# A change to a kernel

A Trainium2 kernel in raw Bass. Each change is traced through the code before it is run; then its result is given, and at the end why.

## The inputs

From the reference program:

~~~python
kernel_name = 'mk_adj_preln_d4_adj_r2_1d2a18'
~~~

The reference program's inputs, by name, type and shape:

~~~text
x: float32 [16, 512, 128]
adj: float32 [512, 512]
L0_gnn_alpha_train: float32 [512]
L0_gnn_w: float32 [128, 128]
L0_gnn_d: float32 [128]
L0_gnn_fc_in_w: float32 [128, 128]
L0_gnn_fc_in_b: float32 [128]
L1_gnn_W: float32 [128, 128]
L1_gnn_a: float32 [256, 1]
L2_gnn_W_lin: float32 [128, 128]
L2_gnn_W_val: float32 [128, 128]
L2_gnn_a: float32 [4, 32]
L2_gnn_W_out: float32 [128, 128]
L2_gnn_src: int32 [256]
L2_gnn_dst: int32 [256]
L3_gnn_Wc: float32 [128, 128]
L3_gnn_bc: float32 [128]
L3_gnn_g1: float32 [128]
L3_gnn_be1: float32 [128]
L3_gnn_Wq: float32 [128, 128]
L3_gnn_Wk: float32 [128, 128]
L3_gnn_Wv: float32 [128, 128]
L3_gnn_Wo: float32 [128, 128]
L3_gnn_bo: float32 [128]
L3_gnn_g2: float32 [128]
L3_gnn_be2: float32 [128]
L3_gnn_W1: float32 [128, 256]
L3_gnn_b1: float32 [256]
L3_gnn_W2: float32 [256, 128]
L3_gnn_b2: float32 [128]
L3_gnn_g3: float32 [128]
L3_gnn_be3: float32 [128]
~~~

## The kernel

This version passes the check below. Parts that the changes do not touch are left out, as marked.

~~~python
from contextlib import ExitStack
from math import comb
import concourse.bass as bass
from concourse import mybir
F32 = mybir.dt.float32
R32 = mybir.dt.float32r
I32 = mybir.dt.int32
BF16 = mybir.dt.bfloat16
ALU = mybir.AluOpType
ACT = mybir.ActivationFunctionType
AX = mybir.AxisListType.X
B, N, D = 16, 512, 128
P = 128
NT = N // P
H = 4
HD = D // H
# ... lines 17 to 22 left out
HB = B // 2
# ... lines 24 to 28 left out
QK_SCALE = float(HD) ** -0.5
MASKED = -1.0e9
NAMES = ["x", "adj", "alpha", "w", "d", "fcw", "fcb", "W1g", "ag", "Wlin", "Wval", "aL2", "Wout", "src", "dst",
         "Wc", "bc", "g1", "be1", "Wq", "Wk", "Wv", "Wo", "bo", "g2", "be2", "W1", "b1", "W2", "b2", "g3", "be3"]
ROWS = ["fcb", "bc", "g1", "be1", "bo", "g2", "be2", "b2", "g3", "be3"]
def need(eng, sem, value):
    if isinstance(value, int) and value <= 0:
        return
    eng.wait_ge(sem, value)
class Shared(dict):
    __getattr__ = dict.__getitem__
def build(nc, t_in, out):
    ctx = ExitStack()
    with ctx:
        def sb(name, shape, dt=F32, c=None):
            return (c or ctx).enter_context(nc.sbuf_tensor(name, shape, dt))
        sems, part = {}, ["start"]
        def sem(name):
            if name not in sems:
                sems[name] = nc.alloc_semaphore(f"{name}_{part[0]}")
            return sems[name]
        bank = [ctx.enter_context(nc.psum_tensor(f"bank{i}", [P, 512], F32)) for i in range(8)]
        x1_dram = nc.dram_tensor("x_after_l0", (B, N, D), F32, kind="Internal").ap()
        x3_dram = nc.dram_tensor("x_after_l2", (B, N, D), F32, kind="Internal").ap()
        res_dram = nc.dram_tensor("attn_residual", (B, N, D), F32, kind="Internal").ap()
        v_dram = nc.dram_tensor("values", (B, N, D), F32, kind="Internal").ap()
        def nodes1(ap, b):
            return ap[bass.ds(b, 1)].rearrange("o (t p) d -> p (o t) d", p=P)
        ident = sb("ident", [P, P])
        ones = sb("ones", [P, P])
        lap_hi = sb("lap_hi", [P, NT, N], R32)
        lap_lo = sb("lap_lo", [P, NT, N], R32)
        mask_gat = sb("mask_gat", [P, NT, N], BF16)
        mask_att = sb("mask_att", [P, NT, N], BF16)
        edge_pick = sb("edge_pick", [P, NT, 2 * E])
        src_rows = sb("src_rows", [P, ET, N])
# ... lines 65 to 76 left out
        head_a = sb("head_a", [P, H, P])
        head_a4 = sb("head_a4", [P, H])
        def row4(name, c=NT):
            return row[name].unsqueeze(1).broadcast_to([P, c, D])
        k = Shared(t_in=t_in, out=out, bank=bank, sem=sem, nodes1=nodes1, row=row, row4=row4, W=W, W1=W1, W2=W2,
                   x1_dram=x1_dram, x3_dram=x3_dram, res_dram=res_dram, v_dram=v_dram, rowv=rowv, b1c=b1c,
                   ident=ident, ones=ones, neg_half=neg_half, lap_hi=lap_hi, lap_lo=lap_lo, mask_gat=mask_gat,
                   mask_att=mask_att, edge_pick=edge_pick, src_rows=src_rows, seg_bias=seg_bias,
                   same_src=same_src, logA=logA, gat_a=gat_a, gat_a2b=gat_a2b, head_a=head_a, head_a4=head_a4)
        one = ExitStack()
        with one:
            def s1(name, shape, dt=F32):
                return sb(name, shape, dt, one)
            adj = s1("adj", [P, NT, N])
            PT_hi = s1("PT_hi", [P, NT, N], R32)
            PT_lo = s1("PT_lo", [P, NT, N], R32)
            G = s1("G", [P, STEPS + 1, D])
            x0T = s1("x0T", [P, B, N])
# ... lines 95 to 109 left out
def wait_alone(eng, semaphore, value, passed):
    need(eng, semaphore, value)
    if not isinstance(value, int):
        eng.sem_inc(passed)
def x0_steps(nc, k):
    sem, xin, z, stats, mv, rs = k.sem, k.xin, k.z, k.stats, k.mv, k.rs
    def load(sp, u, use, b):
        need(sp, sem(f"l0_normed{u}"), use * NT)
# ... lines 118 to 132 left out
    def normalise(dve, u, use):
        dve.wait_ge(sem(f"l0_rstd{u}"), use + 1)
        need(dve, sem(f"l0_turned{u}"), use)
        for t in range(NT):
            nc.vector.tensor_scalar(z[u][:, t, :], xin[u][:, t, :], mv[:, u, t, 0:1], rs[:, u, 1, t:t + 1],
                                    ALU.subtract, ALU.mult).then_inc(sem(f"l0_normed{u}"), 1)
    def turn(pe, u, use, dst):
        pe.wait_ge(sem(f"l0_normed{u}"), (use + 1) * NT)
        for t in range(NT):
            mm = nc.tensor.transpose(dst[:, t * P:(t + 1) * P], z[u][:, t, :], k.ident[:])
# ... lines 143 to 148 left out
def build_tables(nc, k):
    t_in, bank, sem, W, row = k.t_in, k.bank, k.sem, k.W, k.row
    with ExitStack() as c:
        def sb(name, shape, dt=F32):
            return c.enter_context(nc.sbuf_tensor(name, shape, dt))
        asym = sb("asym", [P, NT, N])
        adjT = sb("adjT", [P, NT, N])
# ... lines 156 to 158 left out
        S = [sb(f"S{i}", [P, NT, N], R32) for i in range(2)]
        sqr = sb("sqr", [P, NT * N])
# ... lines 161 to 177 left out
        node_row = sb("node_row", [P, N])
        node_col = sb("node_col", [P, NT])
        pick_s = sb("pick_s", [P, NT, E])
        dst_rows = sb("dst_rows", [P, ET, N])
        a0e = sb("a0e", [P, ET])
        logAb = sb("logAb", [P, ET, P])
        junk = sb("junk", [P, ET, N])
# ... lines 185 to 211 left out
        late_loads = [
# ... lines 213 to 215 left out
            (k.b1c[:], t_in["b1"].rearrange("(k p) -> p k", p=P)),
# ... lines 217 to 230 left out
        def _(pool):
            nc.gpsimd.memset(k.ones[:], 1.0).then_inc(sem("zeroed"), 1)
            nc.gpsimd.memset(k.ident[:], 0.0).then_inc(sem("zeroed"), 1)
# ... lines 234 to 238 left out
            nc.gpsimd.affine_select(out=k.ident[:], in_=k.ident[:], compare_op=ALU.not_equal, fill=1.0, base=0,
                                    pattern=[[-1, P]], channel_multiplier=1).then_inc(sem("ident_ready"), 1)
            nc.gpsimd.iota(node_row[:], [[1, N]], base=0, channel_multiplier=0,
# ... lines 242 to 245 left out
            nc.gpsimd.tensor_scalar(k.mask_gat[:], k.adj[:], 0.0, -BIG, ALU.is_equal, ALU.mult
                                    ).then_inc(sem("masks"), 1)
            nc.gpsimd.tensor_scalar(k.mask_att[:], k.adj[:], 0.0, MASKED / QK_SCALE, ALU.is_le, ALU.mult
# ... lines 249 to 270 left out
        def _(act):
            def square_sum(q):
# ... lines 273 to 275 left out
                need(act, sem("norm_part"), q)
# ... lines 277 to 287 left out
            nc.scalar.copy(S[0][:], asym[:]).then_inc(sem("scaled_act"), 1)
            for q in range(SQUARINGS):
# ... lines 290 to 293 left out
                if q == 3:
                    act.wait_ge(sem("PT"), NT)
                    nc.scalar.copy(k.PT_hi[:], PT).then_inc(sem("P_hi"), 1)
            act.wait_ge(sem("lap"), 2 * NT)
            nc.scalar.copy(k.lap_hi[:], lap[:]).then_inc(sem("lap_hi"), 1)
# ... lines 299 to 302 left out
        def _(dve):
# ... lines 304 to 310 left out
            def scale(q):
                dve.wait_ge(sem("norm_sum"), q + 1)
                nc.vector.reciprocal(nrm[:, q:q + 1], bank[1][:, q:q + 1]).then_inc(sem("nrm"), 1)
                dve.wait_ge(sem("nrm"), q + 1)
                for t in (0, 2):
                    dve.wait_ge(sem("square"), NT * q + t + 1)
                    nc.vector.tensor_scalar(S[(q + 1) % 2][:, t, :], bank[4 + t][:], nrm[:, q:q + 1], None,
                                            ALU.mult).then_inc(sem("scaled_dve"), 1)
            def step_weights():
# ... lines 320 to 324 left out
                nc.vector.reciprocal(sg[:, 2, :], sg[:, 1, :]).then_inc(sem("sig"), 1)
                dve.wait_ge(sem("sig"), 2)
                nc.vector.tensor_scalar(sg[:, 3, :], sg[:, 2, :], DT / 2, None, ALU.mult).then_inc(sem("sig"), 1)
                nc.vector.tensor_scalar(dclip[:], dcol[:], 0.0, 1.0, ALU.max, ALU.min).then_inc(sem("dclip"), 1)
                nc.vector.tensor_scalar(fcb_b[:], k.ones[:], fcb_col[:], None, ALU.mult).then_inc(sem("fcb_wide"), 1)
# ... lines 330 to 332 left out
                nc.vector.tensor_scalar(wTd[:], bank[0][:, 0:P], dclip[:], None, ALU.mult).then_inc(sem("wT"), 1)
# ... lines 334 to 339 left out
                for t in range(NT):
                    nc.vector.tensor_scalar(P_row[:, t, :], k.adj[:, t, :], sg[:, 3, t:t + 1], None, ALU.mult
                                            ).then_inc(sem("p_row"), 1)
                    nc.vector.tensor_scalar(diag[:, t, :], k.ident[:], sg[:, 3, t:t + 1], None, ALU.mult
# ... lines 344 to 352 left out
            def r_first():
                dve.wait_ge(sem("w_eff"), 1)
                nc.vector.tensor_scalar(Rp[:, 1, :], bank[0][:, 0:P], DT, None, ALU.mult
                                        ).then_inc(sem("R_half"), 1)
                nc.vector.tensor_copy(Rp[:, 0, :], k.ident[:]).then_inc(sem("R_half"), 1)
                dve.wait_ge(sem("R_half"), 2)
                nc.vector.scalar_tensor_tensor(Rp[:, 1, :], k.ident[:], 1.0 - DT, Rp[:, 1, :], ALU.mult,
# ... lines 360 to 372 left out
            def bias_levels():
                dve.wait_ge(sem("edge_loaded"), 16 * len(edge_loads))
                nc.vector.tensor_copy(k.gb[:, 0, :], row["fcb"]).then_inc(sem("gb"), 1)
                for q in range(2):
                    dve.wait_ge(sem("bR_product"), q + 1)
                    for m in range(4):
                        i = 1 + 4 * q + m
                        nc.vector.tensor_scalar(k.gb[:, i, :], bank[2 - 2 * q][:, m * D:(m + 1) * D],
                                                float(comb(STEPS, i)), None, ALU.mult).then_inc(sem("gb"), 1)
            def polynomial_start():
                dve.wait_ge(sem("FR"), 3)
                for i in range(STEPS + 1):
                    nc.vector.tensor_scalar(k.G[:, i, :], FR[:, i, :], float(comb(STEPS, i)), None,
                                            ALU.mult).then_inc(sem("G_sum"), 1)
                dve.wait_ge(sem("R_power"), 4)
            def polynomial(first, end):
                for m in range(first, end):
                    dve.wait_ge(sem("G_sum"), STEPS + 1 + sum(STEPS - i for i in range(m)))
                    for i in range(m + 1, STEPS + 1):
                        nc.vector.scalar_tensor_tensor(k.G[:, i, :], Rp[:, m, :], DT * comb(STEPS - i + m, STEPS - i),
                                                       k.G[:, i, :], ALU.mult, ALU.add).then_inc(sem("G_sum"), 1)
# ... lines 394 to 401 left out
            def attention_vectors():
                for q in range(2):
                    nc.vector.tensor_tensor_reduce(junk2[:, q, :], W["W1g"][:], a_rows[:, q, :], 1.0, 0.0, ALU.mult,
                                                   ALU.add, k.gat_a[:, q:q + 1]).then_inc(sem("gat_a"), 1)
                dve.wait_ge(sem("gat_a"), 2)
                nc.vector.tensor_scalar(k.gat_a2b[:], k.ones[:], k.gat_a[:, 1:2], None, ALU.mult
                                        ).then_inc(sem("gat_a"), 1)
                for h in range(H):
                    r = slice(HD * h, HD * h + HD)
                    nc.vector.tensor_copy(k.head_a4[r, h:h + 1], acol[r, :]).then_inc(sem("head_a"), 1)
                    nc.vector.tensor_scalar(k.head_a[r, h, :], k.ones[r, :], acol[r, :], None, ALU.mult
                                            ).then_inc(sem("head_a"), 1)
            def edge_weights():
                dve.wait_ge(sem("rows"), 3 * ET)
                for e in range(ET):
                    dve.wait_ge(sem("adj_picked"), e + 1)
                    nc.vector.tensor_tensor_reduce(junk[:, e, :], bank[2 + e][:], dst_rows[:, e, :], 1.0, 0.0,
                                                   ALU.mult, ALU.add, a0e[:, e:e + 1]
                                                   ).then_inc(sem("edge_weight"), 1)
                nc.vector.tensor_scalar(k.seg_bias[:], k.same_src[:], BIG, -BIG, ALU.mult, ALU.add
# ... lines 422 to 460 left out
            for q in range(2):
                nc.vector.tensor_tensor_reduce(junk2[:, 2 + q, 0:NT], vec[:, 1, :], vec[:, 1 - q, :], 1.0, 0.0,
                                               ALU.mult, ALU.add, dots[:, q:q + 1]).then_inc(sem("dots"), 1)
            dve.wait_ge(sem("dot_sums"), 1)
            nc.vector.reciprocal(lam[:, 0:1], bank[1][:, 65:66]).then_inc(sem("lam"), 1)
            dve.wait_ge(sem("lam"), 1)
            nc.vector.tensor_tensor(lam[:, 1:2], lam[:, 0:1], bank[1][:, 64:65], ALU.mult).then_inc(sem("lam"), 1)
            dve.wait_ge(sem("lam"), 2)
            nc.vector.tensor_scalar(lam[:, 2:3], lam[:, 1:2], 0.5, 1e-8, ALU.mult, ALU.add).then_inc(sem("lam"), 1)
            dve.wait_ge(sem("lam"), 3)
            nc.vector.reciprocal(lam[:, 3:4], lam[:, 2:3]).then_inc(sem("lam"), 1)
            dve.wait_ge(sem("lam"), 4)
            nc.vector.tensor_scalar(two_lam[:], lam[:, 3:4], 2.0, None, ALU.mult).then_inc(sem("lam"), 1)
            dve.wait_ge(sem("lam"), 5)
            for s in range(NT):
                nc.vector.tensor_scalar(lap[:, s, :], adjT[:, s, :], two_lam[:], None, ALU.mult
                                        ).then_inc(sem("lap"), 1)
            dve.wait_ge(sem("lap"), NT)
            for s in range(NT):
                diagonal = lap[:, s, s * P:(s + 1) * P]
                nc.vector.tensor_tensor(diagonal, diagonal, k.ident[:], ALU.subtract).then_inc(sem("lap"), 1)
            edge_weights()
            dve.wait_ge(sem("log_edge"), 1)
            for e in range(ET):
                nc.vector.tensor_scalar(logAb[:, e, :], k.ones[:], k.logA[:, e:e + 1], None, ALU.mult
# ... lines 486 to 495 left out
        def _(pe):
# ... lines 497 to 511 left out
            def turn_weights():
                pe.wait_ge(sem("step_loaded"), 16 * len(step_loads))
                for i, n in enumerate(["w", "Wlin", "Wval", "Wout"]):
                    nc.tensor.transpose(bank[0][:, i * P:(i + 1) * P], raw[n][:], k.ident[:]
                                        ).then_inc(sem("weights_turned"), 1)
                nc.tensor.transpose(bank[3][:, 0:P], raw["fcw"][:], k.ident[:]).then_inc(sem("fc_turned"), 1)
            def turn_p(half):
                pe.wait_ge(sem("p_row"), 3 * NT)
                need(pe, sem("PT"), 2 * half)
                for s in (2 * half, 2 * half + 1):
                    for t in range(NT):
                        mm = nc.tensor.transpose(bank[2 + s % 2][:, t * P:(t + 1) * P],
                                                 P_row[:, t, s * P:(s + 1) * P], k.ident[:])
# ... lines 525 to 557 left out
            for s in range(NT):
                for t in range(NT):
                    mm = nc.tensor.transpose(bank[4 + s][:, t * P:(t + 1) * P], k.adj[:, t, s * P:(s + 1) * P],
                                             k.ident[:])
# ... lines 562 to 595 left out
            for e in range(ET):
                mm = nc.tensor.matmul(bank[0][:, e * P:(e + 1) * P], logAb[:, e, :], k.ident[:], start=True, stop=True)
            mm.then_inc(sem("log_row"), 1)
def build_layer0(nc, k):
    t_in, bank, sem, x0T = k.t_in, k.bank, k.sem, k.x0T
    LEVELS = STEPS + 1
    PAIRS = HB // 2
    with ExitStack() as c:
        def sb(name, shape, dt=F32):
            return c.enter_context(nc.sbuf_tensor(name, shape, dt))
# ... lines 606 to 615 left out
        def _(sp):
            with sp.Fori(0, HB) as b:
                x0.load(sp, 0, b + PAIRS, b + HB)
            for half in range(2):
                for ch in range(NC):
                    for t in range(NT):
                        need(sp, sem(f"l0_stored{t}"), (half * NC + ch) * 16)
# ... lines 623 to 636 left out
        def _(act):
            def level(lev, half):
                for ch in range(NC):
                    act.wait_ge(sem(f"l0_level{ch}"), half * LEVELS * NT + lev * NT + NT)
                    for t in range(NT):
                        act.wait_ge(sem(f"l0_sum{ch}"), half * STEPS * NT + lev * NT + t + 1)
                        nc.scalar.copy(Z_hi[:, t, ch * CB * D:(ch + 1) * CB * D], zs[:, ch, t, :]
# ... lines 644 to 650 left out
        def _(dve):
            def sums(lev, half, ch):
                sl = slice(ch * CB * D, (ch + 1) * CB * D)
                for t in range(NT):
                    dve.wait_ge(sem(f"l0_level{ch}"), half * LEVELS * NT + lev * NT + t + 1)
                    nc.vector.tensor_tensor(zs[:, ch, t, :].rearrange("p (b d) -> p b d", d=D),
                                            bank[ch * NT + t][:].rearrange("p (b d) -> p b d", d=D),
                                            k.gb[:, bass.ds(lev, 1), :].broadcast_to([P, CB, D]),
# ... lines 659 to 663 left out
            def end(half):
                for ch in range(NC):
                    for t in range(NT):
                        dve.wait_ge(sem(f"l0_level{ch}"), (half + 1) * LEVELS * NT - NT + t + 1)
                        nc.vector.tensor_tensor(zs[:, ch, t, :].rearrange("p (b d) -> p b d", d=D),
                                                bank[ch * NT + t][:].rearrange("p (b d) -> p b d", d=D),
                                                k.gb[:, LEVELS - 1:LEVELS, :].broadcast_to([P, CB, D]),
# ... lines 671 to 709 left out
                        pe.wait_ge(sem(f"l0_Zlo{ch}"), half * STEPS * NT + lev * NT)
                        for t in range(NT):
                            if half == 0 and ch == 1 and t == 0:
                                pe.wait_ge(sem("l0_sum1"), lev * NT)
                                x0.turn(pe, 0, lev + PAIRS - 1, bank[-1])
                            elif half == 0 and ch == 1 and t == NT - 1:
                                pe.wait_ge(sem("l0_x00"), lev + PAIRS)
                            p_times(ch, t)
                            x0_times(half, ch, t, k.G[:, bass.ds(lev, 1), :].rearrange("p o d -> p (o d)"), False)
STAGES = ["gat", "edge", "cheb", "att", "ffn"]
LAG = {s: i for i, s in enumerate(STAGES)}
TILES = H * NT
RING_T, RING_E = 3, 4
TAIL = {f"tail{j}": j for j in range(TILES, TILES + 3)}
SCHEDULE = [
    (-1, "gat", "load_x"), (-1, "ffn", "tail16"),
# ... lines 726 to 731 stand in the diff
    (4, "cheb", "cheb_res"), (4, "cheb", "cheb_prop"), (4, "gat", "gat_turn"), (4, "ffn", "ffn_y2"),
    (4, "cheb", "cheb_g"), (4, "att", "load_v"), (4, "gat", "gat_apply"), (4, "ffn", "n2_apply"),
    (4, "cheb", "stack0"), (4, "cheb", "cheb_y"), (4, "ffn", "n2_affine"), (4, "gat", "gat_wh"),
    (4, "cheb", "stack2"), (4, "gat", "gat_wh_out"),
    (5, "gat", "gat_s2"), (5, "ffn", "ffn_turn"), (5, "gat", "gat_s1_out"), (5, "ffn", "ffn_x2T"),
    (5, "ffn", "ffn_b2"),
    (6, "cheb", "stack1"), (6, "gat", "gat_scores"), (6, "ffn", "ffn_gelu"), (6, "cheb", "n1_rstd"),
    (6, "ffn", "ffn_up"), (6, "cheb", "stack3"), (6, "gat", "gat_low"), (6, "cheb", "n1_apply"),
    (7, "cheb", "n1_affine"), (7, "gat", "gat_exp"), (7, "ffn", "n3_rstd"), (7, "gat", "gat_max"),
    (7, "ffn", "ffn_y3"), (7, "gat", "gat_eT0"), (7, "ffn", "ffn_down"),
    (8, "edge", "edge_hg"), (8, "cheb", "cheb_x1"), (8, "gat", "gat_eturn0"), (8, "edge", "edge_gather"),
    (9, "cheb", "cheb_x1turn"), (9, "edge", "edge_x"), (9, "ffn", "n3_apply"), (9, "cheb", "cheb_x1T"),
    (10, "cheb", "cheb_q"), (10, "cheb", "cheb_qsplit"),
    (11, "edge", "edge_xz"), (11, "edge", "edge_store"), (11, "ffn", "store_out"), (11, "cheb", "cheb_qlow"),
    (11, "cheb", "cheb_ksplit"), (11, "gat", "gat_eturn2"), (11, "edge", "edge_z"), (11, "cheb", "cheb_klow"),
    (11, "cheb", "cheb_k"), (11, "gat", "gat_eT2"), (11, "ffn", "n3_affine"),
    (12, "edge", "edge_lb"), (12, "gat", "gat_pv"), (12, "edge", "edge_lcol"), (12, "edge", "edge_max"),
    (12, "edge", "edge_den"), (12, "edge", "edge_exp"), (12, "edge", "edge_le"), (12, "edge", "edge_u"),
    (13, "edge", "edge_scatter"), (13, "edge", "edge_yT"), (13, "ffn", "ffn_final"),
# ... lines 751 to 754 left out
def build_layers(nc, k):
    bank, sem, W, row4 = k.bank, k.sem, k.W, k.row4
    with ExitStack() as c:
        def sb(name, shape, dt=F32):
            return c.enter_context(nc.sbuf_tensor(name, shape, dt))
# ... lines 760 to 765 left out
        hTA = sb("gat_hTs", [P, N])
        gat_T, gat_V, gat_ET = (sb(n, [P, NT, N]) for n in ["gat_Ts", "gat_Vs", "gat_ETs"])
        gat_E = gat_T
        gat_small = sb("gat_small", [P, 8, NT])
        h2, x3 = tile("edge_hs"), tile("x3")
        hg = sb("edge_hgs", [P, 2 * E])
        xz = sb("edge_xzs", [P, E])
        zT = xz
        edge_junk = sb("edge_junk", [P, ET * H, E], BF16)
        edge_small = sb("edge_small", [P, 5, ET * H])
        U = sb("edge_us", [P, ET * D])
        YT = hg
        h3, y1, x1 = (tile("cheb_" + n) for n in ["hs", "y1", "x1s"])
        xpT = x1T = sb("cheb_xTs", [P, N])
        h_hi, h_lo = sb("h_hi", [P, NT, D], R32), sb("h_lo", [P, NT, D], R32)
        qk_hi = [sb(f"{n}_hi", [P, N], R32) for n in "qk"]
        qk_lo = [sb(f"{n}_lo", [P, N], R32) for n in "qk"]
        vS, vD = tile("v_out"), tile("v_in")
        Qs, Ks = sb("Q_parts", [P, H, N], R32), sb("K_parts", [P, H, N], R32)
        att_T, att_E = sb("att_Ts", [P, RING_T, N]), sb("att_Es", [P, RING_E, N])
# ... lines 786 to 791 stand in the diff
        a0, a1, b0, b1, c0, c1, c2, c3 = bank
        def cols(t):
            return slice(t * P, (t + 1) * P)
        def flat(x):
            return x[:].rearrange("p t d -> p (t d)")
        def ready(eng, name, n, count=1, per=1):
            need(eng, sem(name), n * per + count)
        def freed(eng, name, n, per=1):
            need(eng, sem(name), n * per)
        def ready_alone(eng, name, n, count=1, per=1):
            wait_alone(eng, sem(name), n * per + count, sem("waits_passed"))
        def freed_alone(eng, name, n, per=1):
            wait_alone(eng, sem(name), n * per, sem("waits_passed"))
        def ln_stats(dve, tag, n, src):
            stat, mv, _ = ln_mem[tag]
            for t in range(NT):
                nc.vector.bn_stats(stat[:, t, :], src[:, t, :]).then_inc(sem(tag + "_stat"), 1)
            ready_alone(dve, tag + "_stat", n, NT, NT)
            for t in range(NT):
                nc.vector.bn_aggr(mv[:, t, :], stat[:, t, :]).then_inc(sem(tag + "_aggr"), 1)
        def ln_rstd(pool, tag, n):
            _, mv, rs = ln_mem[tag]
            ready_alone(pool, tag + "_aggr", n, NT, NT)
# ... lines 815 to 817 left out
        def ln_scale_bias(pool, tag, n):
            _, mv, rs = ln_mem[tag]
            freed_alone(pool, tag + "_h", n, NT)
            ready_alone(pool, tag + "_aggr", n, NT, NT)
            nc.gpsimd.tensor_scalar(rs[:, 0, :], mv[:, :, 1], EPS, None, ALU.add).then_inc(sem(tag + "_vareps"), 1)
            nc.gpsimd.tensor_scalar(rs[:, 2, :], mv[:, :, 0], -1.0, None, ALU.mult).then_inc(sem(tag + "_vareps"), 1)
# ... lines 824 to 826 left out
            nc.gpsimd.tensor_tensor(rs[:, 3, :], rs[:, 2, :], rs[:, 1, :], ALU.mult).then_inc(sem(tag + "_bias"), 1)
# ... lines 828 to 833 left out
        def ln_apply(dve, tag, n, src, dst):
            _, mv, rs = ln_mem[tag]
            ready(dve, tag + "_rs", n)
            for t in range(NT):
                nc.vector.tensor_scalar(dst[:, t, :], src[:, t, :], mv[:, t, 0:1], rs[:, 1, t:t + 1], ALU.subtract,
                                        ALU.mult).then_inc(sem(tag + "_normed"), 1)
        def affine(pool, tag, n, x, g, b):
            ready(pool, tag + "_normed", n, NT, NT)
            nc.gpsimd.tensor_tensor(x[:], x[:], row4(g), ALU.mult).then_inc(sem(tag + "_aff"), 1)
            ready(pool, tag + "_aff", n, 1, 2)
            nc.gpsimd.tensor_tensor(x[:], x[:], row4(b), ALU.add).then_inc(sem(tag + "_aff"), 1)
        def run(eng, fori, steps, att):
            def iteration(i):
                def n_of(stage):
                    n = i - LAG[stage]
                    return n if not isinstance(i, int) or 0 <= n < B else None
                at = 0
                for j in range(-1, TILES):
                    if j >= 0 and att and n_of("att") is not None:
                        att(n_of("att"), j)
                    while at < len(SCHEDULE) and SCHEDULE[at][0] <= j:
                        _, stage, step = SCHEDULE[at]
                        if (step in steps or att and step in TAIL) and n_of(stage) is not None:
                            steps[step](n_of(stage)) if step in steps else att(n_of(stage), TAIL[step])
# ... lines 858 to 861 left out
            with fori(fill, B) as i:
                iteration(i)
            for i in range(B, B + fill - 1):
# ... lines 865 to 867 left out
        def _(sp):
# ... lines 869 to 871 left out
            def store_x3(n):
                ready_alone(sp, "edge_done", n)
                sp.dma_start(k.nodes1(k.x3_dram, n), x3[:]).then_inc(sem("x3_stored"), 16)
            def store_res(n):
                ready_alone(sp, "cheb_x1", n)
                sp.dma_start(k.nodes1(k.res_dram, n), x1[:]).then_inc(sem("res_stored"), 16)
            def store_v(n):
                ready_alone(sp, "v_out", n)
                sp.dma_start(k.nodes1(k.v_dram, n), vS[:]).then_inc(sem("v_stored"), 16)
            def load_v(n):
                ready_alone(sp, "v_stored", n, 16, 16)
                freed_alone(sp, "att_pv", n)
                sp.dma_start(vD[:], k.nodes1(k.v_dram, n)).then_inc(sem("att_v"), 16)
            def stack(n, which, h):
                ready_alone(sp, f"{'qk'[which]}_lo", n)
                wait_alone(sp, sem("att_score"), n * TILES - TILES + NT * (h + 1), sem("waits_passed"))
                dst = [Qs, Ks][which]
                order = [[0, 0, 1, 1], [0, 1, 0, 1]][which]
                for g in range(4):
                    src = [qk_hi, qk_lo][order[g]][which]
                    sp.dma_start(dst[HD * g:HD * (g + 1), h, :].bitcast(F32), src[HD * h:HD * (h + 1), :].bitcast(F32)
                                 ).then_inc(sem(f"parts{h}"), 16)
            def load_ffn(n):
                ready_alone(sp, "res_stored", n, 16, 16)
                freed_alone(sp, "ffn_y2", n)
                sp.dma_start(xrE[:], k.nodes1(k.res_dram, n)).then_inc(sem("ffn_xr"), 16)
                ready_alone(sp, "x3_stored", n, 16, 16)
                freed_alone(sp, "ffn_fin", n)
                sp.dma_start(x3E[:], k.nodes1(k.x3_dram, n)).then_inc(sem("ffn_x3"), 16)
            def store_out(n):
                ready_alone(sp, "ffn_fin", n)
# ... lines 903 to 912 left out
            }, None)
            for name in ["x3_stored", "res_stored", "v_stored", "out_stored"]:
                sp.wait_ge(sem(name), 16 * B)
        @block.gpsimd
        def _(pool):
            def gat_low(n):
                ready_alone(pool, "gat_small", n, 4, 4)
                wait_alone(pool, sem("gat_exp"), n * NT, sem("waits_passed"))
                for t in range(NT):
                    nc.gpsimd.tensor_scalar(gat_V[:, t, :], gat_T[:, t, :], 0.2, gat_small[:, 5, t:t + 1], ALU.mult,
                                            ALU.add).then_inc(sem("gat_low"), 1)
            def ffn_res(n):
                ready(pool, "ffn_xr", n, 16, 16)
                nc.gpsimd.tensor_tensor(xrE[:], xrE[:], row4("bo"), ALU.add).then_inc(sem("ffn_res"), 1)
            def n2_affine(n):
                affine(pool, "n2", n, y2, "g2", "be2")
# ... lines 929 to 942 stand in the diff
                "cheb_rstd": lambda n: ln_scale_bias(pool, "cheb", n), "n1_rstd": lambda n: ln_rstd(pool, "n1", n),
# ... lines 944 to 950 stand in the diff
                ready(act, made, n)
                if last_reader:
                    freed(act, last_reader, n)
                nc.scalar.activation(dst, src, func, **kw).then_inc(sem(done), 1)
            def gat_exp(n):
                for t in range(NT):
                    ready(act, "gat_max", n, t + 1, NT)
                    nc.scalar.activation(gat_E[:, t, :], gat_V[:, t, :], ACT.Exp, bias=gat_small[:, 4, t:t + 1],
                                         accum_out=gat_small[:, 6, t:t + 1]).then_inc(sem("gat_exp"), 1)
            def gat_eT(n, t0):
                freed(act, "gat_pv", n)
                for t in (t0, t0 + 1):
                    ready(act, "gat_eturn", n, t + 1, NT)
                    nc.scalar.copy(gat_ET[:, :, cols(t)], [a0, a1][t % 2][:].rearrange("p (s q) -> p s q", q=P)
                                   ).then_inc(sem("gat_eT"), 1)
            def cheb_hi(n):
                ready(act, "cheb_h", n, NT, NT)
                freed(act, "cheb_prop", n)
                nc.scalar.copy(h_hi[:], h3[:]).then_inc(sem("cheb_hhi"), 1)
            def ffn_gelu(n):
                freed(act, "ffn_downed", n)
                for q in range(2):
                    ready(act, "ffn_up", n, q + 1, 2)
                    nc.scalar.activation(mT[:, q, :], [b0, b1][q][:], ACT.Gelu, bias=k.b1c[:, q:q + 1]
                                         ).then_inc(sem("ffn_gelu"), 1)
            def edge_exp(n):
                ready(act, "edge_le", n, ET, ET)
                nc.scalar.activation(edge_small[:, 2, :], edge_small[:, 1, :], ACT.Exp).then_inc(sem("edge_exp"), 1)
            def att(n, j):
                if j < TILES:
                    ready(act, "att_T", n, j + 1, TILES)
                    need(act, sem("att_turn"), n * TILES + j + 1 - RING_E)
                    nc.scalar.activation(att_E[:, j % RING_E, :], att_T[:, j % RING_T, :], ACT.Exp, scale=-1.0,
                                         bias=att_small[:, 0, j:j + 1], accum_out=att_small[:, 1, j:j + 1]
                                         ).then_inc(sem("att_exp"), 1)
                i = j - 2
                if 0 <= i < TILES:
                    ready(act, "att_turn", n, i + 1, TILES)
                    if i == 0:
                        freed(act, "att_pv", n)
# ... lines 991 to 997 stand in the diff
                "gat_exp": gat_exp, "gat_eT0": lambda n: gat_eT(n, 0), "gat_eT2": lambda n: gat_eT(n, 2),
                "edge_hg": lambda n: copy(n, hg[:], b0[:], "edge_gathered", "edge_hg", "edge_outed"),
                "edge_xz": lambda n: copy(n, xz[:], b1[:, 0:E], "edge_x", "edge_xz", "edge_lcol"),
                "edge_exp": edge_exp,
                "edge_yT": lambda n: copy(n, YT[:], b0[:], "edge_scattered", "edge_yT", "edge_outed"),
                "edge_apply": lambda n: (freed(act, "edge_gathered", n), ln_relu(act, "edge", n, x2, h2)),
                "cheb_apply": lambda n: (freed(act, "cheb_x1", n), freed(act, "cheb_hlo", n),
                                         ln_relu(act, "cheb", n, x3, h3)),
                "cheb_hi": cheb_hi,
                "cheb_xpT": lambda n: copy(n, xpT[:], c3[:], "cheb_prop", "cheb_xpT", "cheb_v"),
                "cheb_x1T": lambda n: copy(n, x1T[:], c3[:], "x1_turned", "cheb_x1T", "cheb_v"),
                "cheb_qsplit": lambda n: (need(act, sem("parts3"), n * 128),
                                          copy(n, qk_hi[0][:], c3[:], "cheb_q", "q_hi")),
                "cheb_ksplit": lambda n: copy(n, qk_hi[1][:], c3[:], "cheb_k", "k_hi"),
                "cheb_vout": lambda n: (freed(act, "v_stored", n, 16), copy(n, flat(vS), c3[:], "cheb_v", "v_out")),
                "ffn_x2T": lambda n: copy(n, x2T, b0[:], "ffn_turned", "ffn_x2T", "ffn_downed"),
                "ffn_gelu": ffn_gelu,
            }, att)
        @block.vector
        def _(dve):
# ... lines 1018 to 1020 left out
            def gat_apply(n):
                freed(dve, "gat_turned", n)
# ... lines 1023 to 1026 left out
            def gat_scores(n):
                freed(dve, "gat_eturn", n, NT)
                ready_alone(dve, "gat_s2", n)
# ... lines 1030 to 1037 left out
                nc.vector.scalar_tensor_tensor(s[:, 3, :], s[:, 2, :], 0.2, s[:, 2, :], ALU.mult, ALU.max
# ... lines 1039 to 1042 left out
                nc.vector.tensor_scalar(s[:, 5, :], s[:, 0, :], -0.8, None, ALU.mult).then_inc(sem("gat_small"), 1)
# ... lines 1044 to 1048 left out
            def gat_x2(n):
                ready(dve, "gat_exp", n, NT, NT)
                nc.vector.reciprocal(gat_small[:, 7, :], gat_small[:, 6, :]).then_inc(sem("gat_rinv"), 1)
                ready(dve, "gat_rinv", n)
                ready(dve, "gat_pv", n)
                freed(dve, "edge_done", n)
                for t in range(NT):
                    nc.vector.scalar_tensor_tensor(x2[:, t, :], a0[:, cols(t)], gat_small[:, 7, t:t + 1],
                                                   xA[:, t, :], ALU.mult, ALU.add).then_inc(sem("gat_done"), 1)
            def edge_stats(n):
                ready(dve, "gat_done", n, NT, NT)
                freed(dve, "edge_bias", n)
                ln_stats(dve, "edge", n, x2)
            def edge_z(n):
                ready(dve, "edge_xz", n)
                nc.vector.scalar_tensor_tensor(zT[:], xz[:], 0.2, xz[:], ALU.mult, ALU.max
                                               ).then_inc(sem("edge_z"), 1)
            def edge_max(n):
                for h in range(H):
                    if h % 2 == 0:
                        ready_alone(dve, "edge_lb", n, h // 2 + 1, 2)
                    for e in range(ET):
                        nc.vector.tensor_tensor_reduce(
                            edge_junk[:, e * H + h, :], [b0, b1][h // 2][:, (h % 2) * E:(h % 2) * E + E],
                            k.seg_bias[:, e, :], 1.0, -HUGE, ALU.add, ALU.max,
                            edge_small[:, 0, e * H + h:e * H + h + 1]).then_inc(sem("edge_max"), 1)
            def edge_le(n):
                ready(dve, "edge_max", n, ET * H, ET * H)
                ready(dve, "edge_lcol", n)
                for e in range(ET):
                    r = slice(e * H, e * H + H)
# ... lines 1080 to 1082 left out
            def edge_u(n):
                ready(dve, "edge_den", n)
                nc.vector.reciprocal(edge_small[:, 3, :], b0[:, 0:ET * H]).then_inc(sem("edge_rden"), 1)
                ready(dve, "edge_rden", n)
                nc.vector.tensor_tensor(edge_small[:, 4, :], edge_small[:, 2, :], edge_small[:, 3, :], ALU.mult
# ... lines 1088 to 1090 left out
                freed(dve, "edge_scattered", n)
                nc.vector.tensor_tensor(U[:].rearrange("p (g d) -> p g d", d=HD),
                                        b1[:, 0:ET * D].rearrange("p (g d) -> p g d", d=HD),
                                        edge_small[:, 4, :].unsqueeze(2).broadcast_to([P, ET * H, HD]), ALU.mult
                                        ).then_inc(sem("edge_u"), 1)
            def edge_x3(n):
                ready(dve, "edge_outed", n)
                freed(dve, "x3_stored", n, 16)
                freed(dve, "cheb_h", n, NT)
                nc.vector.tensor_tensor(flat(x3), b1[:], flat(x2), ALU.add).then_inc(sem("edge_done"), 1)
            def cheb_stats(n):
                ready(dve, "edge_done", n)
                freed(dve, "cheb_bias", n)
                ln_stats(dve, "cheb", n, x3)
            def cheb_lo(n):
                ready(dve, "cheb_hhi", n)
                freed(dve, "cheb_prop", n)
# ... lines 1108 to 1117 left out
            def cheb_x1(n):
                ready(dve, "n1_aff", n, 2, 2)
                freed(dve, "x1_turned", n)
                freed(dve, "res_stored", n, 16)
                nc.vector.scalar_tensor_tensor(flat(x1), flat(y1), 0.0, flat(h3), ALU.max, ALU.add
                                               ).then_inc(sem("cheb_x1"), 1)
            def split_lo(n, which):
                name = "qk"[which]
                ready(dve, name + "_hi", n)
                need(dve, sem("parts3"), n * 128)
                nc.vector.tensor_tensor(qk_lo[which][:], c3[:], qk_hi[which][:].bitcast(F32), ALU.subtract
                                        ).then_inc(sem(name + "_lo"), 1)
            def att(n, j):
                if j < TILES:
                    need(dve, sem("att_exp"), n * TILES + j + 1 - RING_T)
                    ready_alone(dve, "att_score", n, j + 1, TILES)
# ... lines 1134 to 1143 stand in the diff
                nc.vector.tensor_tensor(flat(y2), b1[:], flat(xrE), ALU.add).then_inc(sem("ffn_y2"), 1)
                ready(dve, "ffn_y2", n)
                ln_stats(dve, "n2", n, y2)
            def n2_apply(n):
                ln_apply(dve, "n2", n, y2, y2)
            def ffn_y3(n):
                ready(dve, "ffn_downed", n)
                ready(dve, "ffn_x2b", n)
                freed(dve, "out_stored", n, 16)
                nc.vector.tensor_tensor(flat(y3), b0[:], flat(y2), ALU.add).then_inc(sem("ffn_y3"), 1)
                ready(dve, "ffn_y3", n)
                ln_stats(dve, "n3", n, y3)
            def n3_apply(n):
                ln_apply(dve, "n3", n, y3, y3)
            def ffn_final(n):
                ready(dve, "n3_aff", n, 2, 2)
                ready(dve, "ffn_x3", n, 16, 16)
                nc.vector.tensor_tensor(flat(y3), flat(y3), flat(x3E), ALU.add).then_inc(sem("ffn_fin"), 1)
            run(dve, dve.Fori, {
                "gat_stats": gat_stats, "gat_apply": gat_apply, "gat_s1_out": gat_wh_out, "gat_scores": gat_scores,
                "gat_max": gat_max, "gat_x2": gat_x2,
                "edge_stats": edge_stats, "edge_z": edge_z, "edge_max": edge_max,
                "edge_le": edge_le, "edge_u": edge_u, "edge_x3": edge_x3,
# ... lines 1167 to 1173 stand in the diff
        def _(pe):
            def turn(dst, src):
                for t in range(NT):
                    mm = nc.tensor.transpose(dst[:, cols(t)], src[:, t, :], k.ident[:])
                return mm
            def by_nodes(dst, left, right):
                for t in range(NT):
                    mm = nc.tensor.matmul(dst[:, cols(t)], left[:, cols(t)], right, start=True, stop=True)
                return mm
            def one(dst, left, right):
                return nc.tensor.matmul(dst, left, right, start=True, stop=True)
            def gat_turn(n):
                ready(pe, "gat_normed", n, NT, NT)
                freed(pe, "gat_done", n, NT)
                turn(a0, zA).then_inc(sem("gat_turned"), 1)
            def gat_wh(n):
                ready(pe, "gat_hT", n)
                freed(pe, "gat_eT", n, NT)
                by_nodes(a1, hTA, W["W1g"][:]).then_inc(sem("gat_wh"), 1)
                for t in range(NT):
                    mm = one(a0[:, t:t + 1], hTA[:, cols(t)], k.gat_a[:, 0:1])
                mm.then_inc(sem("gat_s1"), 1)
            def gat_s2(n):
                ready(pe, "gat_whs", n)
                one(a1[:], k.gat_a2b[:], hTA[:]).then_inc(sem("gat_s2"), 1)
            def gat_eturn(n, t0):
                for t in (t0, t0 + 1):
# ... lines 1201 to 1207 left out
                    for s in range(NT):
                        mm = nc.tensor.transpose([a0, a1][t % 2][:, cols(s)], gat_E[:, t, cols(s)], k.ident[:])
                    mm.then_inc(sem("gat_eturn"), 1)
            def gat_pv(n):
                ready(pe, "gat_eT", n, NT, NT)
                for t in range(NT):
                    for s in range(NT):
                        mm = nc.tensor.matmul(a0[:, cols(t)], gat_ET[:, s, cols(t)], WhA[:, s, :], start=(s == 0),
                                              stop=(s == NT - 1))
                mm.then_inc(sem("gat_pv"), 1)
            def edge_gather(n):
                ready(pe, "edge_h", n, NT, NT)
                need(pe, sem("ffn_y3"), min(n - 2, B) if isinstance(n, int) else n - 2)
                freed(pe, "edge_yT", n)
# ... lines 1222 to 1225 left out
            def edge_x(n):
                ready(pe, "edge_hg", n)
                freed(pe, "edge_done", n)
                one(b1[:, 0:E], W["WlinT"][:], hg[:, 0:E]).then_inc(sem("edge_x"), 1)
            def edge_lb(n):
                ready(pe, "edge_z", n)
                for h in range(H):
                    mm = one([b0, b1][h // 2][:, (h % 2) * E:(h % 2) * E + E], k.head_a[:, h, :], zT[:])
                    if h % 2:
                        mm.then_inc(sem("edge_lb"), 1)
            def edge_lcol(n):
                ready(pe, "edge_max", n, ET * H, ET * H)
                for e in range(ET):
                    mm = one(b0[:, e * H:e * H + H], zT[:, cols(e)], k.head_a4[:])
                mm.then_inc(sem("edge_lcol"), 1)
                for e in range(ET):
                    mm = one(b1[:, cols(e)], hg[:, E + e * P:E + (e + 1) * P], W["WvalT"][:])
                mm.then_inc(sem("edge_v"), 1)
            def edge_den(n):
                ready(pe, "edge_exp", n)
                for e in range(ET):
                    for f in range(ET):
                        mm = nc.tensor.matmul(b0[:, e * H:e * H + H], k.same_src[:, f, cols(e)],
                                              edge_small[:, 2, f * H:f * H + H], start=(f == 0), stop=(f == ET - 1))
                mm.then_inc(sem("edge_den"), 1)
            def edge_scatter(n):
                ready(pe, "edge_u", n)
                for e in range(ET):
                    mm = nc.tensor.matmul(b0[:], U[:, cols(e)], k.src_rows[:, e, :], start=(e == 0),
                                          stop=(e == ET - 1))
                mm.then_inc(sem("edge_scattered"), 1)
            def edge_out(n):
                ready(pe, "edge_yT", n)
                by_nodes(b1, YT, W["WoutT"][:]).then_inc(sem("edge_outed"), 1)
            def cheb_prop(n):
                ready(pe, "cheb_hlo", n)
                freed(pe, "v_out", n)
# ... lines 1263 to 1265 left out
                                              stop=(s == NT - 1 and i == 2))
                mm.then_inc(sem("cheb_prop"), 1)
            def cheb_g(n):
                ready(pe, "cheb_xpT", n)
                by_nodes(c3, xpT, W["Wc"][:]).then_inc(sem("cheb_g"), 1)
            def cheb_x1turn(n):
                ready(pe, "cheb_x1", n)
                turn(c3, x1).then_inc(sem("x1_turned"), 1)
            def cheb_q(n):
                ready(pe, "cheb_x1T", n)
                one(c3[:], W["Wq"][:], x1T[:]).then_inc(sem("cheb_q"), 1)
            def cheb_k(n):
                ready(pe, "q_lo", n)
                one(c3[:], W["Wk"][:], x1T[:]).then_inc(sem("cheb_k"), 1)
            def cheb_v(n):
                ready(pe, "k_lo", n)
                by_nodes(c3, x1T, W["Wv"][:]).then_inc(sem("cheb_v"), 1)
            def att(n, j):
                if j < TILES:
                    h, t = j // NT, j % NT
                    if t == 0:
                        ready(pe, f"parts{h}", n, 128, 128)
                    need(pe, sem("att_T"), n * TILES + j - 1)
                    one([c0, c1][j % 2][:], Qs[:, h, cols(t)], Ks[:, h, :]).then_inc(sem("att_score"), 1)
                i = j - 2
# ... lines 1291 to 1302 stand in the diff
                        for h in range(H):
                            r = slice(HD * h, HD * (h + 1))
                            mm = nc.tensor.matmul(c2[r, :], vD[:, s, r], att_PT[:, h, s, :], start=(s == 0),
                                                  stop=(s == NT - 1))
                    mm.then_inc(sem("att_pv"), 1)
            def ffn_wo(n):
                ready(pe, "att_oT", n)
                need(pe, sem("edge_done"), min(n + 3, B) if isinstance(n, int) else n + 3)
                by_nodes(b1, oT, W["Wo"][:]).then_inc(sem("ffn_wo"), 1)
            def ffn_turn(n):
                ready(pe, "n2_aff", n, 2, 2)
                turn(b0, y2).then_inc(sem("ffn_turned"), 1)
            def ffn_up(n):
                ready(pe, "ffn_x2T", n)
                for q in range(2):
                    one([b0, b1][q][:], k.W1[:, cols(q)], x2T).then_inc(sem("ffn_up"), 1)
            def ffn_down(n):
                ready(pe, "ffn_gelu", n, 2, 2)
                for t in range(NT):
                    for q in range(2):
                        mm = nc.tensor.matmul(b0[:, cols(t)], mT[:, q, cols(t)], k.W2[:, q, :], start=(q == 0),
                                              stop=(q == 1))
                mm.then_inc(sem("ffn_downed"), 1)
            run(pe, pe.Fori, {
# ... lines 1327 to 1332 left out
                "ffn_wo": ffn_wo, "ffn_turn": ffn_turn, "ffn_up": ffn_up, "ffn_down": ffn_down,
            }, att)
# ... lines 1335 to 1338 left out
def kernel(**inputs):
# ... lines 1340 to 1348 left out
    out = nc.dram_tensor("out_x", (B, N, D), F32, kind="ExternalOutput").ap()
# ... lines 1350 to 1352 left out
~~~

## The check

Each version is built for the chip and then run in the instruction-level simulator with its race detector on. The run must end, and the outputs must be finite and agree with the reference within bounds. A version can fail by a data race, a semaphore race, a deadlock, NaN or inf, wrong values, a read of memory that it has not written, or a refusal by the build. The simulator fills memory that was never written with NaN and refuses most reads of bytes that still belong to an earlier tile. The race detector takes semaphore waits and drains, with what follows from them, as order. Queue order serves between TensorE's matmuls and transposes, except in the row-tile case below; on another engine it does not order a compute instruction's write after an earlier compute instruction's read, whatever the distance. It also counts as data races, when nothing orders them, two engines on one PSUM bank and 32-partition quadrant, reads included; two matmuls from different row tiles of one tiling mode into one bank and quadrant; and two Pool instructions in which different Q7 cores both read or both write the same 16 partitions, the cores being counted from each operand's start partition. A wait on an engine's compute instruction covers its earlier compute instructions. Most reads of SBUF or PSUM bytes last written under another tensor's name are refused, padding included.

## Change 1, to the kernel above

~~~diff
--- before.py
+++ after.py
@@ -726,6 +726,7 @@
     (0, "ffn", "tail17"), (0, "cheb", "cheb_rstd"), (0, "cheb", "cheb_stats"),
     (1, "edge", "edge_stats"), (1, "edge", "edge_rstd"), (1, "cheb", "cheb_apply"), (1, "cheb", "cheb_hi"),
     (1, "ffn", "load_ffn"), (1, "ffn", "tail18"),
+    (2, "ffn", "att_scale"),
     (3, "ffn", "ffn_res"), (3, "cheb", "cheb_lo"), (3, "gat", "gat_rstd"), (3, "gat", "gat_stats"),
     (3, "ffn", "ffn_wo"), (3, "edge", "edge_apply"), (3, "cheb", "cheb_xpT"), (3, "gat", "gat_hT"),
     (3, "ffn", "n2_rstd"),
@@ -786,6 +787,7 @@
         att_PT = sb("att_PTs", [P, H, NT, N])
         att_small = sb("att_small", [P, 3, TILES])
         oT = sb("att_oTs", [P, N])
+        row_scale = sb("att_row_scale", [P, N])
         xrE, y2, y3, x3E = (tile("ffn_" + n) for n in ["xr", "y2s", "y3s", "x3"])
         mT = sb("ffn_mT", [P, 2, N])
         x2T = mT[:, 1, :]
@@ -929,14 +931,6 @@
             def ffn_b2(n):
                 ready(pool, "ffn_turned", n)
                 nc.gpsimd.tensor_tensor(y2[:], y2[:], row4("b2"), ALU.add).then_inc(sem("ffn_x2b"), 1)
-            def att(n, j):
-                j -= 1
-                if not 0 <= j < TILES:
-                    return
-                ready_alone(pool, "att_rv", n, j + 1, TILES)
-                e = att_E[:, j % RING_E, :]
-                nc.gpsimd.tensor_scalar(e, e, att_small[:, 2, j:j + 1], 1.0, ALU.mult, ALU.mult
-                                        ).then_inc(sem("att_norm"), 1)
             run(pool, pool.Fori, {
                 "gat_low": gat_low, "ffn_res": ffn_res, "n2_affine": n2_affine, "ffn_b2": ffn_b2,
                 "gat_rstd": lambda n: ln_rstd(pool, "gat", n), "edge_rstd": lambda n: ln_scale_bias(pool, "edge", n),
@@ -944,7 +938,7 @@
                 "n2_rstd": lambda n: ln_rstd(pool, "n2", n), "n3_rstd": lambda n: ln_rstd(pool, "n3", n),
                 "n1_affine": lambda n: affine(pool, "n1", n, y1, "g1", "be1"),
                 "n3_affine": lambda n: affine(pool, "n3", n, y3, "g3", "be3"),
-            }, att)
+            }, None)
         @block.scalar
         def _(act):
             def copy(n, dst, src, made, done, last_reader=None, func=ACT.Copy, **kw):
@@ -991,7 +985,7 @@
                     nc.scalar.copy(att_PT[:, i // NT, :, cols(i % NT)], c2[:].rearrange("p (s q) -> p s q", q=P)
                                    ).then_inc(sem("att_pt"), 1)
                 if j == TILES + 2:
-                    copy(n, oT[:], c2[:], "att_pv", "att_oT", "ffn_wo")
+                    copy(n, row_scale[:], b1[:], "att_rows", "att_spread", "att_oT")
             run(act, act.Fori, {
                 "gat_hT": lambda n: copy(n, hTA[:], a0[:], "gat_turned", "gat_hT", "gat_s2", ACT.Relu),
                 "gat_wh_out": lambda n: copy(n, flat(WhA), a1[:], "gat_wh", "gat_whs", "gat_pv"),
@@ -1134,10 +1128,14 @@
                     nc.vector.tensor_tensor_reduce(att_T[:, j % RING_T, :], [c0, c1][j % 2][:],
                                                    k.mask_att[:, j % NT, :], -QK_SCALE, HUGE, ALU.add, ALU.min,
                                                    att_small[:, 0, j:j + 1]).then_inc(sem("att_T"), 1)
-                if 1 <= j <= TILES:
-                    ready(dve, "att_exp", n, j, TILES)
-                    nc.vector.reciprocal(att_small[:, 2, j - 1:j], att_small[:, 1, j - 1:j]
-                                         ).then_inc(sem("att_rv"), 1)
+                if j == TILES:
+                    ready(dve, "att_exp", n, TILES, TILES)
+                    nc.vector.reciprocal(att_small[:, 2, :], att_small[:, 1, :]).then_inc(sem("att_rv"), 1)
+            def att_scale(n):
+                ready(dve, "att_pv", n)
+                ready(dve, "att_spread", n)
+                freed(dve, "ffn_wo", n)
+                nc.vector.tensor_tensor(oT[:], c2[:], row_scale[:], ALU.mult).then_inc(sem("att_oT"), 1)
             def ffn_y2(n):
                 ready(dve, "ffn_wo", n)
                 ready(dve, "ffn_res", n)
@@ -1167,7 +1165,7 @@
                 "cheb_stats": cheb_stats, "cheb_lo": cheb_lo, "cheb_y": cheb_y,
                 "n1_apply": n1_apply, "cheb_x1": cheb_x1,
                 "cheb_qlow": lambda n: split_lo(n, 0), "cheb_klow": lambda n: split_lo(n, 1),
-                "ffn_y2": ffn_y2, "n2_apply": n2_apply, "ffn_y3": ffn_y3, "n3_apply": n3_apply,
+                "att_scale": att_scale, "ffn_y2": ffn_y2, "n2_apply": n2_apply, "ffn_y3": ffn_y3, "n3_apply": n3_apply,
                 "ffn_final": ffn_final,
             }, att)
         @block.tensor
@@ -1291,12 +1289,20 @@
                 if 0 <= i < TILES:
                     if i == 0:
                         freed(pe, "att_oT", n)
-                    ready(pe, "att_norm", n, i + 1, TILES)
+                    ready(pe, "att_exp", n, i + 1, TILES)
                     need(pe, sem("att_pt"), n * TILES + i)
                     for s in range(NT):
                         mm = nc.tensor.transpose(c2[:, cols(s)], att_E[:, i % RING_E, cols(s)], k.ident[:])
                     mm.then_inc(sem("att_turn"), 1)
                 if j == TILES + 2:
+                    ready(pe, "att_rv", n)
+                    need(pe, sem("edge_done"), min(n + 3, B) if isinstance(n, int) else n + 3)
+                    for t in range(NT):
+                        for h in range(H):
+                            i = h * NT + t
+                            mm = one(b1[HD * h:HD * (h + 1), cols(t)],
+                                     att_small[:, 2, i:i + 1].broadcast_to([P, HD]), k.ident[:])
+                    mm.then_inc(sem("att_rows"), 1)
                     ready(pe, "att_pt", n, TILES, TILES)
                     ready(pe, "att_v", n, 16, 16)
                     for s in range(NT):
~~~

### Trace

1. The hunks, in order.
 - SCHEDULE gains `(2, "ffn", "att_scale")`, after `tail18` at slot 1 and before `ffn_wo` at slot 3.
 - New `row_scale`, [P, 512] fp32, 2048 bytes per partition.
 - Pool's `att` goes, with its `att_rv` wait, its in-place scaling of `att_E` and `att_norm`; Pool's `run` gets `None`.
 - ACT's step j=18 copies `b1` to `row_scale` (waits `att_rows`, `att_oT`; increments `att_spread`).
 - DVE takes one reciprocal [P,16] at j=16 and gains `att_scale`, which multiplies `c2` by `row_scale` into `oT` and increments `att_oT`. The step table gets the name.
 - PE transposes wait on `att_exp`; j=18 first runs 16 matmuls into `b1`.

2. Positions. TILES is 16. `att` has lag 3 and `ffn` lag 4, so `tail16..18` of n run one iteration after tiles 0..15 of n. In that iteration each engine meets: tail16(n); att(n+1,0); tail17(n); att(n+1,1); tail18(n); att(n+1,2); att_scale(n); att(n+1,3); ffn_wo(n). On Pool, `step in steps or att and step in TAIL` is falsy with `att` None, so tails are skipped.

3. Does the algebra hold? `one(b1[32h:32h+32, cols(t)], rv_i broadcast to [P,32], ident)` gives out[m,q] = sum over p of rv[p,i]·ident[p,q] = rv[q,i], with i = h*4+t. `att_PT[:, i // NT, :, cols(i % NT)]` uses the same i, and `c2[r, :]` holds head h on partitions 32h..32h+31 with query on the free axis. Normalising after the value product is therefore the same softmax. First i=0: partitions 0-31, columns 0-127. Last i=15: partitions 96-127, columns 384-511. All 128×512 of `b1` are written before the full-bank copy.

4. Are the matmuls legal? K is 128, M is 32, N is 128, outputs start at 0/32/64/96, as `att_pv` does in `c2`. Every matmul has `start=True`; by the Trainium skill's PSUM page this clears bits over bank × quadrant but not data, and nothing accumulates, so earlier columns survive. Only one row tile is used. The stationary operand has step 0 on the free axis and one row per step in dim 0; the skill's rule constrains only dim 0. The skill does not say a zero step is barred for the weights. This stays a small residual risk.

5. Is `b1` free at tail18? Its earlier users are the edge stage, `ffn_wo`/`ffn_y2` and `ffn_up`/`ffn_gelu`. PE waits `edge_done >= min(n+3, B)`. At n=0 (i=4) that is 3, edges 0..2 done by the previous iteration; `cheb_stats` at slot 0 needs that same `edge_done`, so `edge_x3` lies in the earlier iteration. In the loop n runs to 11, asking 14. At n=13 it asks 16, given in iteration 16. At n=14 no new edge runs; the last reader of `b1` is `ffn_gelu(13)`, and `ffn_down(13)` on PE waited `ffn_gelu` twice per n. Earlier gelu reads are covered by the `ffn_y3` wait in `edge_gather`. After tail18, `ffn_wo(n)` overwrites `b1` only after `att_oT >= n+1`, which follows `att_spread`, hence ACT's read. No gap.

6. `row_scale`: ACT writes after `att_rows >= n+1` and `att_oT >= n`, so DVE's read for n-1 is over. DVE reads after `att_spread >= n+1`. First write precedes first read under the same name.

7. `c2` and `oT`: `att_scale` waits `att_pv >= n+1`. PE's transpose 0 of n+1 waits `freed(pe, "att_oT", n)` in its own numbering, i.e. att_oT >= n+1, so DVE has read `c2`. `oT` is rewritten after `ffn_wo >= n`. One PSUM input and one SBUF input on DVE is legal.

8. Does that wait deadlock? PE at att(n+1,2) issues score 2 first (needs att_T 16(n+1)+1, from DVE tile 0), then blocks for `att_oT`. DVE's att(n+1,2) needs att_exp 16(n+1) and att_score 16(n+1)+3, both already available; then att_scale needs `att_pv` and `att_spread`. ACT's tail18 stands before its att(n+1,2), after `cheb_apply` and `cheb_hi`; those need Pool's `cheb_rstd`, fed by DVE's `cheb_stats` at slot 0. PE's tail18 needs att_pt 16(n+1), from ACT's tail17. Nothing returns to the blocked transpose. In the drain there is no next `att`, so it is simpler.

9. `att_small`: the j=16 reciprocal waits att_exp 16(n+1), reads row 1. ACT's exp (n+1,0) overwrites row 1 only after att_T 16(n+1)+1, a later DVE instruction, which covers the reciprocal. Row 2 is read by PE after `att_rv >= n+1`; the next reciprocal on DVE comes after att_scale(n), whose `att_pv` wait covers PE's reads. This closes.

10. What did the removed waits carry? `att_E` is now read by PE after `att_exp`, overwritten after `att_turn` at distance 4. DVE's per-tile `att_exp` wait is gone, yet `need(... j + 1 - RING_T)` still guards `att_T` within a batch, and the `j == TILES` wait on `att_exp` covers tile 15 before the next batch's tile 0 reuses its slot. Pool's `att_rv` waits also covered earlier DVE work; its remaining steps each have their own waits: `ln_rstd` on `_aggr`, `ln_scale_bias` on `_h` and `_aggr`, `affine` on `_normed`, `ffn_res` on `ffn_xr`, `ffn_b2` on `ffn_turned`, `gat_low` on `gat_small` and `gat_exp`. Rewriting `rs` follows DVE's previous `ln_apply` through `_aggr`, or ACT through `_h`. No printed line still waits on `att_norm`.

11. Semaphores: `att_oT` now rises only on DVE, `att_spread` only on ACT, `att_rows` only on PE, `att_rv` once per n on DVE. No wait can be met by two unordered increments.

12. Space. 2048 bytes are added. The printed tensors, with E=256, sum to roughly 56 KB persistent and 151 KB in the layers before the change. Tensors in lines 65-76 and 760-765 are left out, so the total cannot be closed. The skill's SBUF page gives about 208 KiB usable (212,992 bytes); an estimate near 210,000 after the change fits narrowly.

13. Weighing. No race, hang or wrong index was found. The riskiest new access is PE's write of `b1` in tail18, closed by the `edge_done` wait and, in the drain once no new edge runs, by `ffn_down`'s `ffn_gelu` wait. What remains is a build refusal over space or the zero-step weights. The forecast is a pass.

Verdict before the run: it passes the check (chance of passing: 80 in 100).

### Result

The version passed the check. It also gave the right result on a Trainium2 chip.

## Why change 1 passed

A near version deadlocked:

~~~text
DeadlockException: Deadlock detected!
simulate(): machine quiescent with 11 timeline(s) still parked — deadlock:
  Core 0: DVE waits for PE, PE waits for ACT, ACT waits for DVE.
  The program has branches, so an instruction said to be still to come may never run.
  Core 0: DVE is stuck at I-4162 (CustomDveAnt, kernel.py:1128): att_score_layers (Sem108) is 16 and must be >= 17. PE I-5706 (Matmult, kernel.py:1182) would add 1, but comes 1 instruction after I-5705, where PE is stuck; 79 more instructions would add to it.
[cut]
~~~

From that version to this one:

~~~diff
--- before.py
+++ after.py
@@ -985,6 +985,6 @@
                     nc.scalar.copy(att_PT[:, i // NT, :, cols(i % NT)], c2[:].rearrange("p (s q) -> p s q", q=P)
                                    ).then_inc(sem("att_pt"), 1)
-                if j == TILES + 1:
-                    copy(n, row_scale[:], c0[:], "att_rows", "att_spread", "att_oT")
+                if j == TILES + 2:
+                    copy(n, row_scale[:], b1[:], "att_rows", "att_spread", "att_oT")
             run(act, act.Fori, {
                 "gat_hT": lambda n: copy(n, hTA[:], a0[:], "gat_turned", "gat_hT", "gat_s2", ACT.Relu),
@@ -1282,6 +1282,4 @@
                 if j < TILES:
                     h, t = j // NT, j % NT
-                    if j == 0:
-                        freed(pe, "att_spread", n)
                     if t == 0:
                         ready(pe, f"parts{h}", n, 128, 128)
@@ -1297,14 +1295,13 @@
                         mm = nc.tensor.transpose(c2[:, cols(s)], att_E[:, i % RING_E, cols(s)], k.ident[:])
                     mm.then_inc(sem("att_turn"), 1)
-                if j == TILES + 1:
+                if j == TILES + 2:
                     ready(pe, "att_rv", n)
-                    need(pe, sem("att_T"), n * TILES + TILES)
+                    need(pe, sem("edge_done"), min(n + 3, B) if isinstance(n, int) else n + 3)
                     for t in range(NT):
                         for h in range(H):
                             i = h * NT + t
-                            mm = one(c0[HD * h:HD * (h + 1), cols(t)],
+                            mm = one(b1[HD * h:HD * (h + 1), cols(t)],
                                      att_small[:, 2, i:i + 1].broadcast_to([P, HD]), k.ident[:])
                     mm.then_inc(sem("att_rows"), 1)
-                if j == TILES + 2:
                     ready(pe, "att_pt", n, TILES, TILES)
                     ready(pe, "att_v", n, 16, 16)
~~~

The place most open to breakage was where the spread reciprocals sit in PSUM while the next batch's scores are already being issued. `SCHEDULE` puts `tail16` before tile 0 of batch n+1, but `tail17` after it and `tail18` after tile 1.

The near version made the rows in `tail17` in `c0`, which the scores also use. Its `freed(pe, "att_spread", n)` stood before score 0 of n+1, yet the matmuls leading to that increment came later on PE.

The message fits batch 1. DVE needs `att_score` at 17 and has 16. PE I-5706 would add one, but PE is stuck at I-5705, likely that removed wait. ACT is likely held in its own tile 0 on `att_T`, before its spread copy.

Here the rows go to `b1`, so score 0 needs no such wait. `need(pe, sem("edge_done"), min(n + 3, B) if isinstance(n, int) else n + 3)` asks only for edges finished in the previous iteration. In the drain, once no new edge runs, `ffn_down`'s wait on `ffn_gelu` covers the last readers. `ffn_wo` rewrites `b1` only after `att_oT`, hence after ACT's read.

The `att_oT` wait before transpose 0 is safe because score 2 precedes it on PE. The rule, from the code: a queue must not wait for something that follows from its own later instruction.

The trace in hindsight. The forecast was right. Steps 5 and 8 decided it: `b1` is free, and the `att_oT` wait stands after score 2.

Step 12 is false: printed tensors summing to "roughly 56 KB persistent and 151 KB" recount, with E=256 and `tile` taken as [P, NT, D] fp32, to 39,952 and 141,792 bytes before the change. The estimate "near 210,000" rests on that miscount: with the 2,048 added bytes the printed tensors come to 183,792, and the left-out ones are unknown. Step 8's link from `cheb_apply` to `cheb_rstd` rests on left-out `ln_relu` lines. Step 8's last sentence is also false: in the drain `att` still runs for n=13 to 15, at i=16 to 18, so only the last drain iteration has no next `att`; the order argued for the loop covers the others.

The result settles the space doubt and the zero-step stationary operand of step 4: both were accepted, on the chip too.

To carry over. When a software-pipelined kernel borrows a PSUM bank for a tail step, lay out each engine's order across the overlapping iterations. Check that a wait guarding the bank does not stand before the same queue's instruction from which its increment follows.
